# A change to a kernel

A Trainium2 kernel in raw Bass. Each change is traced through the code before it is run; then its result is given, and at the end why.

## The inputs

The reference program's inputs, by name, type and shape:

~~~text
x: float32 [1250, 512]
src: int32 [40000]
dst: int32 [40000]
edge_weight1: float32 [40000, 1]
L0_gnn_eps: float32 [4]
L0_gnn_We: float32 [4, 1, 512]
L0_gnn_be: float32 [4, 512]
L0_gnn_W1: float32 [4, 512, 512]
L0_gnn_b1: float32 [4, 512]
L0_gnn_gamma: float32 [4, 512]
L0_gnn_beta: float32 [4, 512]
L0_gnn_W2: float32 [4, 512, 512]
L0_gnn_b2: float32 [4, 512]
~~~

## The kernel

This version passes the check below. Parts that the changes do not touch are left out, as marked.

~~~python
import itertools
import numpy as np
import concourse.bass as bass
from concourse import mybir
from contextlib import ExitStack
def gnn_layers(nc, x_pad, src_t, src_late, dst_t, w_t, We, be, W1, W2, b2, vectors, eps, out):
    fp32 = mybir.dt.float32
    bf16 = mybir.dt.bfloat16
    fp32r = mybir.dt.float32r
    i32 = mybir.dt.int32
    u8 = mybir.dt.uint8
    fp16 = mybir.dt.float16
    ALU = mybir.AluOpType
    ACT = mybir.ActivationFunctionType
    P = 128
    L, D, _ = W1.shape
# ... lines 17 to 19 left out
    T_PAD = src_t.shape[1]
    EDGES = 32 * N
    WIN, RUN, MARGIN = 32, 4, 16
    PAIR = 16
    WINDOWS = PAIR // RUN
    STEP = 2 * PAIR
# ... lines 26 to 29 left out
    QUADS = STEP // 4
# ... lines 31 to 34 left out
    GUARD = 2 * P
    PLACED = HALF + 2 * MARGIN
    table = nc.dram_tensor("node_table", (N, D), fp32, kind="Internal").ap()
    def quads_of(pair, runs, tiles, sizes):
# ... lines 39 to 41 left out
        return [[(pair * PAIR + 4 * q + k, pair * PAIR + j, window[j]) for k, j in enumerate(turns[end - size:end])]
                for q, (size, end) in enumerate(zip(sizes, ends))]
# ... lines 44 to 57 left out
    LONG = 8
    LONG_A_STEP = STEP // LONG
    LONG_RUNS = LONG_A_STEP * len(SORTED)
    SORTED_TILES = LONG * LONG_RUNS
    NEAR_BLOCKS = [3, 4, 5, 6, 7, 8]
# ... lines 63 to 67 left out
    KEY_BITS, NODE_SHIFT = 17, 6
# ... lines 69 to 72 left out
    EXTRA_RUNS = slice(2 * LONG_A_STEP + 1, LONG_RUNS, LONG_A_STEP)
    TWO_RUNS = [slice(LONG_A_STEP + 1, LONG_A_STEP + 2), slice(LONG_A_STEP + 3, LONG_RUNS, LONG_A_STEP)]
    THIRDS = (LONG_RUNS - LONG_A_STEP) // 2
    EXTRAS = list(range(LONG_RUNS)[EXTRA_RUNS])
# ... lines 77 to 79 left out
    REST_TILES = LONG - 2
# ... lines 81 to 83 left out
    near_ws = nc.dram_tensor("near_ws", (P + len(EXTRAS), 2, P), fp32, kind="Internal").ap()
    near_srcs = nc.dram_tensor("near_srcs", (P + len(EXTRAS), P), u8, kind="Internal").ap()
    SOON = 2 * LONG_A_STEP
    SPREAD = ([(a, a + SOON) for a, _ in LANES_OF[0:2]],
              [(a + SOON, z) for a, z in LANES_OF[0:2]] + [LANES_OF[2], (P, P + len(EXTRAS))])
    SPREAD_AT = {lane: at for at, lane in enumerate(lane for group in SPREAD for a, z in group for lane in range(a, z))}
    LONG_WINDOWS = [0, 1, LONG, LONG + 1]
    def nears(run):
        return 3 if run in range(LONG_RUNS)[THREE_RUNS] or run in EXTRAS else 2
    IN_WINDOW = [[0, 3, 1, 2], [4, 5, 6, 7], [2, 0, 3, 1], [4, 5, 6, 7]]
    IN_FIRST = [[(2, 3, 2, 3), (0, 1, 5, 1), (5, 4, 0, 4), (6, 7, 6, 7)]] * 2
    def first_quads():
        return [[(4 * q + win, PAIR * (q // 4) + LONG * (win // 2) + IN_FIRST[q // 4][q % 4][win], win)
                 for win in range(WINDOWS)] for q in range(QUADS)]
    def sorted_quads():
        return [[(4 * q + win, PAIR * (q // 4) + LONG * (win // 2) + IN_WINDOW[win][q % 4], win)
                 for win in range(WINDOWS)] for q in range(QUADS)]
# ... lines 101 to 105 left out
    NEAR_TILES = [(i, q, slot, tile) for i in SORTED for q in range(QUADS)
# ... lines 107 to 109 left out
    def lane_of(k):
        i, _, _, tile = NEAR_TILES[k]
        run = LONG_A_STEP * i + tile // LONG
        if tile % LONG == 2 and run in EXTRAS:
            return P + EXTRAS.index(run)
# ... lines 115 to 121 left out
    def made_at(l):
        places = {}
        for k, (i, q, _, _) in enumerate(NEAR_TILES):
            places.setdefault(max(QUADS * i + q - LEAD, -1), []).append(k)
# ... lines 126 to 134 left out
    ORDER = [BLOCKS - 1] + list(range(BLOCKS - 1))
# ... lines 136 to 143 left out
    ONEHOTS = 10
# ... lines 145 to 153 left out
    with ctx:
# ... lines 155 to 175 left out
        src_all = sb("src_all", [P, T_PAD], i32)
        def early(c, k, n=T_PAD):
            return hT[:, c, GUARD + k:GUARD + k + n]
        dst_all = early(0, C * P).bitcast(i32)
        w_all = early(1, C * P)
        rest = early(2, C * P)
        starts = early(3, C * P)
        def spare(slot, n, at=0):
            return rows[:, slot:slot + -(-(at + n) // D), :].rearrange("p s d -> p (s d)")[:, at:at + n]
        def by_run(k):
            return spare(6, SORTED_TILES, SORTED_TILES * k).rearrange("p (r j) -> p r j", j=LONG)
        def by_lane(k):
            return spare(2 * k, LONG * P).rearrange("p (j n) -> p j n", j=LONG)
        def lane_runs(array, lanes, times=1):
            a, z = lanes
            return array[:, :, a:z].rearrange("p j (t r) -> p j t r", t=times)
        def of_runs(array, runs, times=1):
            some = array[:, runs, :].rearrange("p r j -> p j r")
            return some.unsqueeze(2).to_broadcast([P, LONG, times, some.shape[2]])
        moves, keys, weights = by_lane(0), by_lane(1), by_lane(2)
        chosen = [by_run(c) for c in range(KINDS)]
        run_keys, moved, before_any, chosen_any, near_from = [by_run(KINDS + k) for k in range(5)]
        edge_at = spare(15, SORTED_TILES).rearrange("p (r j) -> p r j", j=LONG)
# ... lines 199 to 206 stand in the diff
            return hT[:, 1 + e % 3, GUARD:GUARD + (LONG - 1) * P].rearrange("p (j n) -> p j n", n=P)
        src_fast = sb("src_fast", [P, T_PAD], i32)
        negw_fast = sb("negw_fast", [P, T_PAD])
        near = sb("near", [P, KINDS, LONG_RUNS, LONG], bf16)
        up_to = sb("up_to", [P, P], bf16)
        all_of = sb("all_of", [P, P], bf16)
        counts = sb("counts", [P, 2 + KINDS])
        near_src = sb("near_src", [P, P], u8)
        near_w = sb("near_w", [P, 2, P], fp32r)
        extra_src = sb("extra_src", [P, P], u8)
        extra_w = hT[:, 0, GUARD:GUARD + 2 * P].bitcast(fp32r).rearrange("p (v n) -> p v n", v=2)
        extra_key = sb("extra_key", [P, len(EXTRAS)], i32)
        extra_ints = sb("extra_ints", [P, 2, len(EXTRAS)], i32)
        extra_values = sb("extra_values", [P, 2, len(EXTRAS)])
        extra_edges = hT[:, 0, GUARD + 2 * P:GUARD + 2 * P + 2 * LONG * len(EXTRAS)].rearrange("p (e j v) -> p e j v", j=LONG, v=2)
        minus_place = hT[:, 0, GUARD + 3 * P:GUARD + 3 * P + LONG * len(EXTRAS)].rearrange("p (e j) -> p e j", j=LONG)
        minus_from = sb("minus_from", [P, 1])
        run_delta = sb("run_delta", [P, LONG_RUNS])
        within = sb("within", [P, SORTED_TILES], i32)
        node_in = sb("node_in", [P, 2])
# ... lines 227 to 238 left out
        ident = sb("ident", [P, P])
# ... lines 240 to 246 left out
        flag = sb("flag", [1, 1], i32)
# ... lines 248 to 267 left out
        src_one = sb("src_one", [P, 1], i32)
# ... lines 269 to 274 left out
        pair_ps = [pb(f"pair_ps{h}", [P, D]) for h in range(2)]
        uT_ps = pb("uT_ps", [P, C, P])
        h_ps = pb("h_ps", [P, C, P])
        y_ps = [pb(f"y_ps{b}", [P, D]) for b in range(3)]
        cols_ps = y_ps[2][:, P:2 * P]
        node_ps = y_ps[2][:, 2 * P:2 * P + BLOCKS]
        base_ps = h_ps[:, :, :].rearrange("p c n -> p (c n)")[:, 0:T_PAD]
        turned_uT = uT_ps[:, :, :].rearrange("p c n -> p (c n)")
        extra_ps = y_ps[0][:, 0:2 * len(EXTRAS)].rearrange("p (e v) -> p e v", v=2)
        extra_turned_ps = h_ps[:, 0:2, :]
        w_ps = h_ps[:, 0, 0:6]
        w_sum_ps = h_ps[:, 0, 8:11]
        before_ps = [bank[:, a:a + SORTED_TILES].rearrange("p (r j) -> p r j", j=LONG)
                     for bank, a in ((y_ps[0], 0), (y_ps[1], 0), (pair_ps[0], 0))]
        bad_ps = h_ps[:, :, :].rearrange("p c n -> p (c n)")[:, T_PAD:T_PAD + 2 + KINDS]
        node_in_ps = y_ps[2][:, 2 * P + BLOCKS:2 * P + BLOCKS + 2]
# ... lines 291 to 294 left out
        x_loaded = [sem(f"x_loaded{k}") for k in range(BLOCKS // 2)]
        dst_loaded = sem("dst_loaded")
        w_loaded = sem("w_loaded")
        src_loaded = sem("src_loaded")
        be_loaded = sem("be_loaded")
        We_loaded = sem("We_loaded")
        iotas = sem("iotas")
        cleared = sem("cleared")
        prep = sem("prep")
        row_ready = sem("row_ready")
        base_spread = sem("base_spread")
        place_ready = sem("place_ready")
        w_onehot_ready = [sem(f"w_onehot_ready{h}") for h in range(2)]
        w_summed = [sem(f"w_summed{h}") for h in range(2)]
        negw_ready = sem("negw_ready")
        w_copied = sem("w_copied")
        bad_counted = sem("bad_counted")
        bad_summed = sem("bad_summed")
        w_shifted = sem("w_shifted")
        w_placed = sem("w_placed")
        w_sum_ready = sem("w_sum_ready")
# ... lines 316 to 326 stand in the diff
        We_hi_ready = sem("We_hi_ready")
        We_rows = sem("We_rows")
        extra_places_ready = sem("extra_places_ready")
        extra_squared = sem("extra_squared")
        extra_onehot_ready = sem("extra_onehot_ready")
        extra_summed = sem("extra_summed")
        extra_kept = sem("extra_kept")
        extra_parted = sem("extra_parted")
        extra_split = sem("extra_split")
        extra_turned = sem("extra_turned")
        extra_hi_ready = sem("extra_hi_ready")
        extra_src_ready = sem("extra_src_ready")
        extra_w_ready = sem("extra_w_ready")
        tile_ready = sem("tile_ready")
        near_src_written = sem("near_src_written")
        src_spread = [sem(f"src_spread{g}") for g in range(len(SPREAD))]
        consts_ready = sem("consts_ready")
        src_onehot_ready = sem("src_onehot_ready")
        tile_gathered = sem("tile_gathered")
        hi_ready = sem("hi_ready")
        lo_ready = sem("lo_ready")
# ... lines 348 to 356 left out
        landed = [sem(f"landed{q}") for q in range(QUADS)]
        v_ready = [sem(f"v_ready{q}") for q in range(QUADS)]
        quad_summed = [sem(f"quad_summed{q}") for q in range(QUADS)]
# ... lines 360 to 410 left out
        def row_numbers(m):
            return hT[m:m + 1, :, ROW_GUARD:ROW_GUARD + ROW_PIECE].bitcast(i32)
# ... lines 413 to 416 left out
        def rest_of_last(l):
            return y_ps[TILES_A_LAYER % 2][:, 0:D // 2].rearrange("p (c n) -> p c n", n=P)
        def sums_of(c, l, i):
            return rest_of_last(l)[:, c - C // 2, :] if i == BLOCKS - 1 and c >= C // 2 else uT_ps[:, c, :]
        def last_h(c):
            return [h_ps[:, 0, :], pair_ps[0][:, 0:P], pair_ps[1][:, 0:P], uT_ps[:, 0, :]][c]
        SLOW_SUMS = 8
        def real_rows(b):
# ... lines 425 to 427 left out
            return [(a, z, b * P - MARGIN + a) for a, z in zip(cuts, cuts[1:])]
# ... lines 429 to 442 left out
        def fast_tiles(array):
            return array[:, 0:SORTED_TILES].rearrange("p (r j) -> p r j", j=LONG)
        def by_turn(bank, at, n):
            return bank[:, at:at + n * P].rearrange("p (j n) -> p n j", j=n)
        turned_src = by_turn(pair_ps[0], 0, 4), by_turn(y_ps[1], 0, 2)
        turned_rows = by_turn(pair_ps[1], 0, 4), by_turn(y_ps[1], 2 * P, 2)
        turned_w = by_turn(y_ps[0], 0, 4), by_turn(turned_uT, 0, 2)
# ... lines 450 to 452 left out
        def placings(turned):
            first, last = turned
# ... lines 455 to 466 left out
        def y_half(h):
            return y_ps[(BLOCKS - 1 + h) % 3][:, HALVES[h]]
# ... lines 469 to 473 left out
        def hi_part(k):
            b = ORDER[k]
            if b in NEAR_BLOCKS:
                nc.scalar.copy(table_parts[0:USED, 0, b - NEAR_BLOCKS[0], :], table_stage(b)[0:USED, :]).then_inc(hi_ready, 1)
        def lo_part(k, layer):
            b = ORDER[k]
            if b in NEAR_BLOCKS:
                at = b - NEAR_BLOCKS[0]
                nc.vector.wait_ge(hi_ready, PARTS_A_LAYER * layer + parts_done(k))
                nc.vector.tensor_tensor(table_parts[0:USED, 1, at, :], table_stage(b)[0:USED, :], table_parts[0:USED, 0, at, :],
# ... lines 484 to 487 left out
        def _(sp):
# ... lines 489 to 512 left out
            def load_w_rows(l, k):
                if k >= ONEHOTS:
                    sp.wait_ge(tile_gathered, TILES_A_LAYER * l + k + 1 - ONEHOTS)
                at = 2 * (k % ONEHOTS)
                if k >= len(w_rows):
                    sp.wait_ge(w_rows[k % len(w_rows)], w_rows_count(l, k - len(w_rows)))
                sp.dma_start(src_onehot[USED:P, at:at + 2, :].bitcast(fp32),
# ... lines 520 to 543 left out
            def spread_src(g):
                for a, z in SPREAD[g]:
                    at = SPREAD_AT[a]
                    sp.dma_start(src_bc[0:USED, at:at + z - a, :].rearrange("q b p -> q (b p)"),
                                 near_srcs[a:z, :].rearrange("(o b) p -> o (b p)", o=1).to_broadcast(
                                     [USED, (z - a) * P])).then_inc(src_spread[g], 16)
            sp.wait_ge(sort_act, NEAR_SRC_READY)
            sp.dma_start(near_srcs[0:P, :], near_src[:, :]).then_inc(near_src_written, 16)
# ... lines 552 to 555 left out
            sp.dma_start(near_srcs[P:P + len(EXTRAS), :], extra_src[0:len(EXTRAS), :]).then_inc(near_src_written, 16)
            sp.wait_ge(sort_dve, NEAR_W_READY)
            sp.dma_start(near_ws[0:P, :, :], near_w[:, :, :].bitcast(fp32)).then_inc(near_w_written, 16)
            sp.wait_ge(extra_w_ready, 1)
            sp.dma_start(near_ws[P:P + len(EXTRAS), :, :],
                         extra_w[0:len(EXTRAS), :, :].bitcast(fp32)).then_inc(near_w_written, 16)
# ... lines 562 to 617 left out
        def _(pool):
# ... lines 619 to 629 left out
            nc.gpsimd.memset(hT[:, :, 0:GUARD], 0.0).then_inc(cleared, 1)
            def gather_quad(q, i, early):
                for slot, tile, _ in STEPS[i][q]:
                    if tile in ELSEWHERE[i] or is_early(i, tile) != early:
                        continue
                    t = STEP * i + tile
                    nc.gpsimd.indirect_dma_start(
                        rows[:, slot, :], None, table[:, :],
                        bass.IndirectOffsetOnAxis(src_fast[:, t:t + 1], 0)).then_inc(landed[q], 16)
            pool.wait_ge(flag_ready, 1)
            slow = pool.value_load(flag[0:1, 0:1], min_val=0, max_val=1)
            def layer_begins(l):
                for g in range(len(WRITTEN)):
                    pool.wait_ge(table_written[g], written_count(g, l + 1))
                pool.wait_ge(x_updated, BLOCKS * l + 1)
            def gather_early(l):
                for q in range(QUADS):
                    pool.wait_ge(quad_summed[q], BLOCKS * l + 1)
                pool.wait_ge(table_written[0], written_count(0, l + 1))
                pool.wait_ge(lo_ready, PARTS_A_LAYER * l + parts_done(WRITTEN[0] - 1))
# ... lines 650 to 658 stand in the diff
                for l in range(L):
                    gather_early(l)
                    layer_begins(l)
                    pool.wait_ge(lo_ready, PARTS_A_LAYER * (l + 1))
                    for q in range(QUADS):
                        gather_quad(q, 0, False)
                    for i in range(1, BLOCKS):
                        for q in range(QUADS):
                            pool.wait_ge(quad_summed[q], BLOCKS * l + i + 1)
                            gather_quad(q, i, False)
            with pool.Else():
                for l in range(L):
                    layer_begins(l)
                    with pool.Fori(0, T) as t:
                        pool.wait_ge(slow_cols, T * l + t + 1)
                        pool.sem_inc(slow_waited, 1)
                        nc.gpsimd.indirect_dma_start(
                            rows[:, 0, :], None, table[:, :],
                            bass.IndirectOffsetOnAxis(src_one[:, 0:1], 0)).then_inc(slow_landed, 16)
                    pool.nop()
        @block.scalar
        def _(act):
            def keep_consts():
                nc.scalar.copy(cols_ps, cols[:, 0:P])
                nc.scalar.copy(node_in_ps, node_in[:, :]).then_inc(consts_ready, 1)
# ... lines 684 to 686 left out
            nc.scalar.copy(We_ps[:, :], We_bc[:, :]).then_inc(We_ready, 1)
            act.wait_ge(sort_dve, WEIGHTS_READY)
            negw_runs = fast_tiles(negw_all)
            all_runs = slice(0, LONG_RUNS)
            nc.scalar.copy(lane_runs(weights, (0, 3 * LONG_RUNS), 3), of_runs(negw_runs, all_runs, 3))
            nc.scalar.copy(lane_runs(weights, LANES_OF[2]), of_runs(negw_runs, THREE_RUNS))
            nc.scalar.copy(lane_runs(weights, EARLY_LANES), of_runs(negw_runs, FIRST_RUNS)).then_inc(sort_act, 1)
            def keep_lanes(to, banks, turned_at):
                for h, bank in enumerate(banks):
                    act.wait_ge(sort_pe, turned_at + h)
                    nc.scalar.copy(to[:, h * D:(h + 1) * D], bank[:, :]).then_inc(sort_act, 1)
            keep_lanes(lane_keys, pair_ps, KEYS_TURNED)
            keep_lanes(lane_moves, y_ps[0:2], MOVES_TURNED)
            keep_lanes(lanes[:, 1, :].bitcast(fp32), pair_ps, WEIGHTS_TURNED)
            nc.scalar.copy(We_hi[0:1, :], We_bc[0:1, :]).then_inc(We_hi_ready, 1)
            def make_extra_onehot(e):
                if e == 0:
                    act.wait_ge(extra_places_ready, 1)
                if e >= 3:
                    act.wait_ge(extra_summed, e - 2)
                for j in range(LONG - 1):
                    last = nc.scalar.activation(extra_onehot(e)[:, j, :], cols[:, 0:P], ACT.Square,
                                                bias=minus_place[:, e, j:j + 1])
                last.then_inc(extra_squared, 1)
                act.wait_ge(extra_squared, e + 1)
                nc.scalar.activation(extra_onehot(e), extra_onehot(e), ACT.Relu, scale=-1.0,
                                     bias=1.0).then_inc(extra_onehot_ready, 1)
            for k in range(BLOCKS):
                if k < len(EXTRAS):
                    make_extra_onehot(k)
                act.wait_ge(staged, k + 1)
                hi_part(k)
# ... lines 719 to 736 stand in the diff
            def copy_w(b):
                act.wait_ge(w_summed[0], b + 2)
                act.wait_ge(w_summed[1], b + 2)
                for h in range(2):
                    nc.scalar.mul(pair_w[:, h, :], w_ps[:, 3 * h:3 * h + 3], -1.0).then_inc(w_copied, 1)
            def next_w(b):
                act.wait_ge(w_copied, 2 * b)
                nc.scalar.copy(pair_w[:, 2, :], pair_w[:, 1, :]).then_inc(w_shifted, 1)
                act.wait_ge(w_shifted, b)
                copy_w(b)
            def scale_u(n, i):
                if n:
                    act.wait_ge(u_turned, n)
                nc.scalar.activation(u[:, :], x_now[:, i, :], ACT.Identity, scale=eps1[:, 0:1]).then_inc(u_scaled, 1)
            def slow_scale_u(n, i):
                act.wait_ge(block_summed, n + 1)
                nc.scalar.copy(w_sum_cur[:, :], w_sum[:, bass.ds(i, 1)])
                nc.scalar.activation(u[:, :], x_now[:, bass.ds(i, 1), :].rearrange("p o d -> p (o d)"),
                                     ACT.Identity, scale=eps1[:, 0:1]).then_inc(u_scaled, 1)
            def copy_pair(h, n, summed, value):
                act.wait_ge(block_summed, n + 1)
                act.wait_ge(summed, value)
                nc.scalar.copy(pair_sb[:, h, :], pair_ps[h][:, :]).then_inc(pair_copied[h], 1)
            def make_tiles(l, place):
                for k in MADE[l].get(place, []):
# ... lines 762 to 769 left out
                    nc.scalar.activation(rows[:, slot, :], y_ps[k % 2][:, :], ACT.Relu).then_inc(tile_ready, 1)
            def finish_block(n):
                act.wait_ge(block_summed, n + 2)
                act.wait_ge(h_summed, n + 1)
                nc.scalar.copy(uT[:, :, :], uT_ps[:, :, :]).then_inc(uT_copied, 1)
            def finish_h(n, i):
                act.wait_ge(h_summed, n + 2)
                at = P * i + GUARD - MARGIN
                for c in range(C):
                    last = nc.scalar.activation(hT[:, c, at:at + P], h_ps[:, c, :], ACT.Identity,
                                                bias=vec[:, 0, c:c + 1])
                last.then_inc(h_copied, 1)
            def slow_finish_h(n, i):
                act.wait_ge(h_summed, n + 2)
                for c in range(C):
                    last = nc.scalar.activation(
                        hT[:, c:c + 1, bass.ds(P * i + GUARD - MARGIN, P)].rearrange("p o n -> p (o n)"),
                        h_ps[:, c, :], ACT.Identity, bias=vec[:, 0, c:c + 1])
# ... lines 788 to 790 left out
            def layer_begins(l):
                act.wait_ge(vectors_loaded, VECTORS * (l + 1))
                nc.scalar.activation(eps1[:, :], eps_cur[:, :], ACT.Identity, bias=1.0).then_inc(eps_ready, 1)
                act.wait_ge(eps_ready, l + 1)
            def edges(l):
                for i in range(BLOCKS):
                    n = BLOCKS * l + i
                    first = QUADS * i
# ... lines 799 to 815 left out
                    if 0 < i:
                        finish_block(n - 1)
                        nc.scalar.copy(carry[:, :], pair_sb[:, 1, :]).then_inc(carry_copied, 1)
# ... lines 819 to 828 left out
                nc.scalar.copy(pair_sb[:, 1, 0:D // 2], pair_ps[1][:, 0:D // 2]).then_inc(pair_copied[1], 1)
                nc.scalar.copy(pair_sb[:, 1, D // 2:D], pair_ps[1][:, D // 2:D]).then_inc(rest_copied, 1)
                act.wait_ge(half_block_summed, l + 1)
                act.wait_ge(h_summed, n + 1)
                nc.scalar.copy(uT[:, 0:C // 2, :], uT_ps[:, 0:C // 2, :]).then_inc(half_uT_copied, 1)
                act.wait_ge(h_copied, n + 1)
                nc.scalar.activation(unread[:, :], eps_col[:, :], ACT.Sqrt)
            def slow_edges(l):
                act.wait_ge(src_loaded, 16)
                act.wait_ge(negw_ready, 1)
                with act.Fori(0, T) as t:
                    act.wait_ge(slow_done, T * l + t + 1)
                    nc.scalar.copy(src_one[:, :], src_all[:, bass.ds(t, 1)])
                    nc.scalar.copy(row_one[:, :], row_all[:, bass.ds(t, 1)])
                    nc.scalar.copy(negw_one[:, :], negw_all[:, bass.ds(t, 1)]).then_inc(slow_cols, 1)
# ... lines 844 to 848 left out
            def dense(l):
                def std_of(g):
                    f = GROUPS[g]
                    act.wait_ge(var_ready, C * l + f.stop)
                    nc.scalar.activation(std[:, f], mv[:, f, 1], ACT.Sqrt, bias=eps_col[:, 0:1]).then_inc(std_ready, 1)
                def bn_relu(b, c):
                    at = GUARD - MARGIN + P * b
                    nc.scalar.activation(hT[:, c, at:at + P], hT[:, c, at:at + P], ACT.Relu,
                                         bias=bn_bias[:, c:c + 1], scale=bn_scale[:, c:c + 1]).then_inc(hr_ready, 1)
# ... lines 858 to 869 left out
                def prepare_layer():
                    act.wait_ge(We_loaded, 16 * (l + 2))
                    nc.scalar.copy(We_ps[:, :], We_bc[:, :]).then_inc(We_ready, 1)
                    nc.scalar.copy(We_hi[0:1, :], We_bc[0:1, :]).then_inc(We_hi_ready, 1)
                relu_places = [0] + list(range(AHEAD, BLOCKS))
                if l == L - 1:
                    def ln_std_of(k):
                        b = ORDER[k]
                        act.wait_ge(ln_var_ready, k + 1)
                        nc.scalar.activation(ln_std[:, b:b + 1], ln_mv[:, b, 1:2], ACT.Sqrt,
                                             bias=eps_col[:, 0:1]).then_inc(ln_std_ready, 1)
# ... lines 881 to 917 left out
        def _(dve):
# ... lines 919 to 935 left out
            nc.vector.tensor_scalar(ident[:, :], cols[:, 0:P], part[:, 0:1], None, ALU.is_equal)
            then_wait(nc.vector.tensor_scalar(within[:, :], src_all[:, 0:SORTED_TILES], float(MARGIN), None, ALU.add))
            nc.vector.memset(near[:, :, :, :], 0.0)
            then_wait(nc.vector.tensor_scalar(within[:, :], within[:, :], P - 1, None, ALU.bitwise_and))
# ... lines 940 to 956 left out
            nc.vector.scalar_tensor_tensor(near[:, 2, FIRST_RUNS, :], sorted_src[:, FIRST_RUNS, :], float(P * 4 - MARGIN),
                                           early_from, ALU.is_lt, ALU.add).then_inc(sort_dve, 1)
            then_wait(nc.vector.tensor_scalar(minus_from[:, :], part[:, :], float(LONG_A_STEP), None, ALU.is_lt))
            for low, op in ((LANES_OF[1][0], ALU.is_ge), (LANES_OF[1][0], ALU.is_ge),
                            (LANES_OF[1][0] + LONG_A_STEP, ALU.is_lt), (LANES_OF[2][0], ALU.is_ge)):
                then_wait(nc.vector.scalar_tensor_tensor(minus_from[:, :], part[:, :], float(low), minus_from[:, :], op, ALU.add))
            then_wait(nc.vector.tensor_scalar(minus_from[:, :], minus_from[:, :], float(-2 * P), float(2 * P - kind_from(0)),
                                              ALU.mult, ALU.add))
            nc.vector.tensor_copy(src_fast[:, :], src_all[:, :]).then_inc(sort_dve, 1)
# ... lines 966 to 987 left out
            for g, (a, z) in enumerate(zip(SHORT_RUNS, SHORT_RUNS[1:] + [T_PAD - whole])):
# ... lines 989 to 1001 left out
            dve.wait_ge(sort_pe, BEFORE_COUNTED)
# ... lines 1003 to 1033 left out
            then_wait(nc.vector.scalar_tensor_tensor(run_keys[:, :, :], sorted_src, float(1 << NODE_SHIFT), run_keys[:, :, :],
# ... lines 1035 to 1038 left out
            nc.vector.tensor_copy(lane_runs(keys, EARLY_LANES), of_runs(run_keys, FIRST_RUNS)).then_inc(sort_dve, 1)
            def make_onehot(to, at, tiles):
                return nc.vector.tensor_tensor(
                    to, cols_ps[:, 0:WIN].unsqueeze(1).to_broadcast([P, tiles, WIN]),
                    local_all[:, at:at + tiles].unsqueeze(2).to_broadcast([P, tiles, WIN]), ALU.is_equal)
            def make_src_onehot(l, k):
# ... lines 1045 to 1049 left out
                at = 2 * (k % ONEHOTS)
                nodes = node_in_ps if k >= FIRST_MATCHED else node_in[:, :]
                nc.vector.tensor_tensor(
                    src_onehot[0:USED, at:at + 2, :], nodes[0:USED, :].unsqueeze(2).to_broadcast([USED, 2, P]),
# ... lines 1054 to 1060 left out
            dve.sem_inc(sort_dve, 1)
            nc.vector.tensor_copy(negw_fast[:, :], negw_all[:, :]).then_inc(sort_dve, 1)
# ... lines 1063 to 1065 left out
            for m, (c, runs, size) in enumerate(PARTED):
                of_kind = (THIRDS + len(EXTRAS) if (c, runs) == (2, LATER_RUNS) else len(range(LONG_RUNS)[runs])) * size
# ... lines 1068 to 1073 left out
            for g, at in enumerate(windows):
                last = nc.vector.tensor_scalar(place_in[at, :], part[at, :], float(-WIN * g), None, ALU.add)
            then_wait(last)
            nc.vector.scalar_tensor_tensor(mask[:, :], node[:, :], float(N), mask_lo[:, :], ALU.is_lt, ALU.mult)
            for g, at in enumerate(windows):
                pairs = 2 * len(SORTED)
                for a, z, begins in ((0, pairs, LONG_WINDOWS), (pairs, 2 * BLOCKS - 1, RUNS)):
                    nc.vector.tensor_scalar(target[at, a:z], base_ps[at, PAIR * a + begins[g]:PAIR * z:PAIR],
                                            place_in[at, 0:1], None, ALU.add)
                first = whole + SHORT_RUNS[g]
                last = nc.vector.tensor_scalar(target[at, 2 * BLOCKS - 1:2 * BLOCKS], base_ps[at, first:first + 1],
                                               place_in[at, 0:1], None, ALU.add)
# ... lines 1086 to 1095 left out
                dve.wait_ge(w_placed, b + 1)
                return nc.vector.tensor_reduce(w_sum[:, b:b + 1], w_sum_ps, mybir.AxisListType.X, ALU.add)
            dve.sem_inc(negw_ready, 1)
            def move_lanes(k):
                shift = 1 << k
                end = LONG * P - shift
                then_wait(nc.vector.tensor_scalar(lane_mask[:, 0:end], lanes[:, 0, shift:shift + end],
                                                  shift << KEY_BITS, None, ALU.bitwise_and))
                then_wait(nc.vector.copy_predicated(
                    lanes[:, :, 0:end], lane_mask[:, 0:end].unsqueeze(1).to_broadcast([P, 2, end]),
                    lanes[:, :, shift:shift + end]))
            dve.wait_ge(sort_act, WEIGHTS_KEPT + 1)
            then_wait(nc.vector.scalar_tensor_tensor(lanes[:, 0, :], lane_moves[:, :], KEY_BITS, lane_keys[:, :],
                                                     ALU.logical_shift_left, ALU.bitwise_or))
            dve.wait_ge(be_loaded, 16)
            for k, b in enumerate(ORDER):
                dve.wait_ge(x_loaded[b // 2], 16)
                nc.vector.tensor_tensor(table_stage(b), x_now[:, b, :], be_bc[:, :], ALU.add).then_inc(staged, 1)
                if k < MOVES:
                    move_lanes(k)
# ... lines 1116 to 1122 stand in the diff
            nc.vector.tensor_scalar(extra_ints[:, 0, :], extra_key[:, :], NODE_SHIFT,
                                    (1 << KEY_BITS - NODE_SHIFT) - 1, ALU.logical_shift_right, ALU.bitwise_and)
            nc.vector.tensor_scalar(extra_ints[:, 1, :], extra_key[:, :], (1 << NODE_SHIFT) - 1, None,
                                    ALU.bitwise_and).then_inc(extra_parted, 1)
            dve.wait_ge(extra_parted, 1)
            nc.vector.tensor_copy(extra_values[:, 0, :], extra_ints[:, 0, :]).then_inc(extra_split, 1)
            dve.wait_ge(sort_act, NEAR_W_BEGUN)
            nc.vector.scalar_tensor_tensor(near_w[:, 1, :], lanes[:, 1, 0:P].bitcast(fp32), -0.5,
                                           near_w[:, 0, :], ALU.mult, ALU.subtract).then_inc(sort_dve, 1)
            dve.wait_ge(extra_hi_ready, 1)
            nc.vector.tensor_scalar(extra_src[0:len(EXTRAS), :], extra_turned_ps[0:len(EXTRAS), 0, :], float(-kind_from(2)), None,
                                    ALU.add).then_inc(extra_src_ready, 1)
            nc.vector.scalar_tensor_tensor(extra_w[0:len(EXTRAS), 1, :], extra_turned_ps[0:len(EXTRAS), 1, :], -0.5,
                                           extra_w[0:len(EXTRAS), 0, :], ALU.mult, ALU.subtract).then_inc(extra_w_ready, 1)
            dve.wait_ge(We_hi_ready, 1)
            nc.vector.tensor_tensor(We_lo[0:1, :], We_bc[0:1, :], We_hi[0:1, :], ALU.subtract).then_inc(We_parts_ready, 1)
            for k in (BLOCKS - 2, BLOCKS - 1):
                lo_part(k, 0)
            dve.wait_ge(row_numbers_loaded, 16 * C * len(ROW_TILES))
            places = hT[0:len(ROW_TILES), :, ROW_GUARD:ROW_GUARD + ROW_PIECE].bitcast(i32)
# ... lines 1143 to 1146 left out
            dve.wait_ge(sort_act, NEGW_FAST_READY)
            local_runs = fast_tiles(local_all)
            for runs, tiles, values in placings(turned_rows):
                nc.vector.tensor_copy(local_runs[:, runs, tiles], values)
# ... lines 1151 to 1162 left out
            dve.sem_inc(sort_dve, 1)
            def split_w(b):
                left = negw_fast[:, STEP * b:STEP * (b + 1)]
# ... lines 1166 to 1170 left out
            def messages(q, l, i):
                dve.wait_ge(landed[q], landed_count(q, l, i))
                for slot, tile, _ in STEPS[i][q]:
# ... lines 1174 to 1181 left out
                    last = nc.vector.scalar_tensor_tensor(rows[:, slot, :], We_ps[:, :], negw_fast[:, t:t + 1], row,
# ... lines 1183 to 1223 left out
            def edge_step(l, i):
                n = BLOCKS * l + i
                for h in range(2):
# ... lines 1227 to 1229 left out
                    for q in range(4 * h, 4 * h + 4):
                        for k in MATCHED[l].get(QUADS * i + q, []):
# ... lines 1232 to 1261 left out
            def edges(l):
                if l == 0:
                    for k in MATCHED[l][-1]:
                        make_src_onehot(l, k)
                    dve.wait_ge(sort_act, NEGW_FAST_READY)
# ... lines 1267 to 1290 left out
            def slow_edges(l):
# ... lines 1292 to 1304 left out
                with dve.Fori(0, T) as t:
# ... lines 1306 to 1312 left out
                    for b in range(BLOCKS):
# ... lines 1314 to 1318 left out
                        nc.vector.tensor_tensor(sums[:, b, :], sums[:, b, :], y_ps[0][:, :],
# ... lines 1320 to 1338 left out
            def dense(l):
                dve.wait_ge(added_loaded, ADDED * (l + 1))
                def add_b2(k, b):
                    dve.wait_ge(y_summed, BLOCKS * l + k + 1)
                    nc.vector.tensor_tensor(y_stage(b), y_ps[k % 3][:, :], b2_bc[:, :], ALU.add).then_inc(y_added, 1)
# ... lines 1344 to 1411 left out
        def _(pe):
            pe.wait_ge(sort_dve, NEAR_READY)
# ... lines 1414 to 1418 left out
            last.then_inc(sort_pe, 1)
# ... lines 1420 to 1423 left out
            def lanes_at(array):
                return lambda j: array[:, j, :]
            def turn_lanes(banks, tile_of):
                for h, bank in enumerate(banks):
                    for j in range(C):
                        last = nc.tensor.matmul(bank[:, j * P:(j + 1) * P], tile_of(C * h + j), ident[:, :],
                                                start=True, stop=True, is_transpose=True)
                    last.then_inc(sort_pe, 1)
            pe.wait_ge(sort_dve, MOVES_READY)
            turn_lanes(pair_ps, lanes_at(keys))
            turn_lanes(y_ps[0:2], lanes_at(moves))
            pe.wait_ge(sort_act, KEYS_KEPT + 1)
            turn_lanes(pair_ps, lanes_at(weights))
            def turn_values(bank, array, a, z):
                for j in range(a, z):
                    last = nc.tensor.matmul(bank[:, (j - a) * P:(j - a + 1) * P], array[:, j * P:(j + 1) * P],
                                            ident[:, :], start=True, stop=True, is_transpose=True)
                last.then_inc(sort_pe, 1)
            pe.wait_ge(sort_act, MOVES_KEPT + 1)
            for e in range(len(EXTRAS)):
                pe.wait_ge(extra_onehot_ready, e + 1)
                for j in range(LONG - 1):
                    last = nc.tensor.matmul(extra_ps[:, e, :], extra_onehot(e)[:, j, :], extra_edges[:, e, j, :],
# ... lines 1447 to 1465 stand in the diff
                if b:
                    pe.wait_ge(w_sum_ready, b)
                    pe.wait_ge(w_copied, 2 * b)
                    pe.wait_ge(h_copied, b)
                for h in range(2):
                    pe.wait_ge(w_onehot_ready[h], b + 1)
                    tiles, firsts, lasts = tiles_of(
                        [[t for t in quad if not is_near(b, t[1])] for quad in STEPS[b]], h)
                    for t in tiles:
                        _, tile, win = t
                        j = tile - h * PAIR
                        last = nc.tensor.matmul(w_ps[WIN * win:WIN * (win + 1), 3 * h:3 * h + 3],
                                                onehot_bf(h)[:, j, :], w_parts_cur[:, tile, :],
                                                start=t in firsts, stop=t in lasts)
                    last.then_inc(w_summed[h], 1)
            def place_w(b):
                pe.wait_ge(w_copied, 2 * b + 2)
                pe.wait_ge(place_ready, b + 1)
                nc.tensor.matmul(w_sum_ps, place0(b, P), pair_w[:, 0, :], start=True, stop=False, skip_group_check=True)
                if b:
                    nc.tensor.matmul(w_sum_ps[0:PLACED - HALF, :], place1(b - 1, HALF, PLACED), pair_w[:, 2, :],
                                     start=False, stop=False, skip_group_check=True)
                nc.tensor.matmul(w_sum_ps[HALF:P, :], place1(b, 0, HALF), pair_w[:, 1, :],
                                 start=False, stop=True, skip_group_check=True).then_inc(w_placed, 1)
            def sum_quad(q, l, i):
                h, quad = q // 4, STEPS[i][q]
                _, firsts, lasts = tiles_of(STEPS[i], h)
                pe.wait_ge(v_ready[q], BLOCKS * l + i + 1)
                if any(is_near(i, tile) for _, tile, _ in quad):
                    pe.wait_ge(tile_ready, TILES_A_LAYER * l + near_through(i, q))
                for t in quad:
                    slot, tile, win = t
                    last = nc.tensor.matmul(pair_ps[h][WIN * win:WIN * (win + 1), :],
                                            onehot[:, h, tile - h * PAIR, :], rows[:, slot, :],
                                            start=t in firsts, stop=t in lasts)
                last.then_inc(quad_summed[q], 1)
            def edge_step(l, i):
                n = BLOCKS * l + i
                final = i == BLOCKS - 1
                for q in range(QUADS):
                    if q % 4 == 0:
# ... lines 1507 to 1518 stand in the diff
                    if q == 0 and l == 0 and i == 0:
                        sum_w(0)
                    if q == 1 and l == 0:
                        place_w(i)
                    if q == 3 and final:
                        open_block(n, l, i, True)
                    if q == 4 and final:
                        add_first_pair(n, l, i)
                    if q == 6 and not final and l == 0:
                        sum_w(i + 1)
            def gather_tiles(l, place):
                for k in MADE[l].get(place, []):
                    pe.wait_ge(src_onehot_ready, TILES_A_LAYER * l + k + 1)
                    pe.wait_ge(w_rows[k % len(w_rows)], w_rows_count(l, k))
                    if k == 0:
                        pe.wait_ge(lo_ready, PARTS_A_LAYER * (l + 1))
                        pe.wait_ge(We_rows, 64 * (l + 1))
                        if l:
                            pe.wait_ge(y_added, BLOCKS * l)
                    if k > 1:
                        pe.wait_ge(tile_ready, TILES_A_LAYER * l + k - 1)
                    for part, b in PLACES:
                        last = nc.tensor.matmul(y_ps[k % 2][:, :], src_onehot[:, 2 * (k % ONEHOTS) + b, :],
                                                table_parts[:, part, 2 * pair_of(k) + b, :],
                                                start=(part, b) == PLACES[0], stop=(part, b) == PLACES[-1])
                    last.then_inc(tile_gathered, 1)
            def open_block(n, l, i, pairs):
# ... lines 1546 to 1548 left out
                for c, f in enumerate(chunks):
                    to = sums_of(c, l, i) if pairs else uT_ps[:, c, :]
                    last = nc.tensor.matmul(to, u[:, f], ident[:, :],
                                            start=(c == 0 or pairs and i == BLOCKS - 1 and c == C // 2),
                                            stop=not pairs, is_transpose=True, skip_group_check=True)
# ... lines 1554 to 1611 left out
            def edges(l):
                gather_tiles(l, -1)
                for i in range(BLOCKS):
                    edge_step(l, i)
                idle_products(y_ps[1 - TILES_A_LAYER % 2][:, :], GAP)
                close_last(BLOCKS * l + i, l, i)
                product_last(BLOCKS * l + i, l, i)
            def slow_edges(l):
                with pe.Fori(0, T) as t:
                    for b in range(BLOCKS):
                        pe.wait_ge(slow_onehot, BLOCKS * (T * l + t) + b + 1)
                        nc.tensor.matmul(y_ps[0][:, :], onehot_block, rows[:, 1, :],
# ... lines 1624 to 1627 left out
            def dense(l):
                idle_products(y_ps[0][:, :], WARM)
                pe.wait_ge(W2_loaded, 16 * C * (l + 1))
                for k, (m, c) in enumerate(HR_ORDER[:-C]):
                    if m < AHEAD:
                        pe.wait_ge(hr_ready, C * BLOCKS * l + k + 1)
                    elif c == 0:
# ... lines 1635 to 1637 left out
                    at = GUARD - MARGIN + P * ORDER[m]
                    last = nc.tensor.matmul(y_ps[m % 3][:, :], hT[:, c, at:at + P], W2_sb[:, c, :],
# ... lines 1640 to 1643 left out
                at = GUARD - MARGIN + P * ORDER[-1]
                for h, f in enumerate(HALVES):
                    pe.wait_ge(y_added, BLOCKS * (l + 1) - 3 + h)
                    for c in range(C):
                        last = nc.tensor.matmul(y_half(h), hT[:, c, at:at + P], W2_sb[:, c, f],
# ... lines 1649 to 1660 left out
def kernel(**inputs):
    import concourse.bacc as bacc
    from concourse.bass_utils import run_bass_kernel_spmd
    P, STEP, MARGIN = 128, 32, 16
    x = np.asarray(inputs["x"])
    N, D = x.shape
# ... lines 1667 to 1669 left out
    def padded(a, size, fill, before=0):
# ... lines 1671 to 1699 left out
~~~

## The check

Each version is built for the chip and then run in the instruction-level simulator with its race detector on. The run must end, and the outputs must be finite and agree with the reference within bounds. A version can fail by a data race, a semaphore race, a deadlock, NaN or inf, wrong values, a read of memory that it has not written, or a refusal by the build. The simulator fills memory that was never written with NaN and refuses most reads of bytes that still belong to an earlier tile. The race detector takes semaphore waits and drains, with what follows from them, as order. Queue order serves between TensorE's matmuls and transposes, except in the row-tile case below; on another engine it does not order a compute instruction's write after an earlier compute instruction's read, whatever the distance. It also counts as data races, when nothing orders them, two engines on one PSUM bank and 32-partition quadrant, reads included; two matmuls from different row tiles of one tiling mode into one bank and quadrant; and two Pool instructions in which different Q7 cores both read or both write the same 16 partitions, the cores being counted from each operand's start partition. A wait on an engine's compute instruction covers its earlier compute instructions. Most reads of SBUF or PSUM bytes last written under another tensor's name are refused, padding included.

## Change 1, to the kernel above

~~~diff
--- before.py
+++ after.py
@@ -199,8 +199,8 @@
         lane_keys, lane_moves = spare(11, LONG * P).bitcast(i32), spare(13, LONG * P).bitcast(i32)
         lane_mask = spare(26, LONG * P).bitcast(i32)
         lanes = rows[:, 28:32, :].bitcast(i32).rearrange("p (w s) d -> p w (s d)", w=2)
-        lane_ints = spare(0, 2 * REST_TILES * P).bitcast(i32).rearrange("p (v n) -> p v n", v=2)
-        lane_values = spare(3, 2 * REST_TILES * P).rearrange("p (v n) -> p v n", v=2)
+        lane_ints = spare(6, 2 * REST_TILES * P).bitcast(i32).rearrange("p (v n) -> p v n", v=2)
+        lane_values = spare(9, 2 * REST_TILES * P).rearrange("p (v n) -> p v n", v=2)
         We_hi = carry[:, :].bitcast(fp32r)
         We_lo = uT[:, :, :].rearrange("p c n -> p (c n)").bitcast(fp32r)
         def extra_onehot(e):
@@ -316,11 +316,11 @@
         sort_dve = sem("sort_dve")
         sort_pe = sem("sort_pe")
         sort_act = sem("sort_act")
-        NEAR_READY, SRC_BEGUN, MOVES_READY, WEIGHTS_READY, NEGW_BEGUN, LANES_MOVED, NEAR_W_READY, ROWS_PLACED = range(1, 9)
+        NEAR_READY, SRC_BEGUN, MOVES_READY, WEIGHTS_READY, NEGW_BEGUN, SRC_MOVED, LANES_MOVED, NEAR_W_READY, ROWS_PLACED = range(1, 10)
         BEFORE_COUNTED, KEYS_TURNED, MOVES_TURNED, WEIGHTS_TURNED = 1, 2, 4, 6
         SRC_TURNED, ROWS_TURNED, NEGW_TURNED, LAST_TURNED = range(8, 12)
-        KEYS_KEPT, MOVES_KEPT, WEIGHTS_KEPT, VALUES_READY, NEAR_SRC_READY, NEAR_W_BEGUN, SRC_FAST_READY, NEGW_FAST_READY = (
-            2, 4, 6, 8, 9, 10, 11, 12)
+        KEYS_KEPT, MOVES_KEPT, WEIGHTS_KEPT = 2, 4, 6
+        SRC_VALUES_READY, NEAR_SRC_READY, VALUES_READY, NEAR_W_BEGUN, SRC_FAST_READY, NEGW_FAST_READY = range(8, 14)
         near_w_written = sem("near_w_written")
         w_rows = [sem(f"w_rows{k}") for k in range(ONEHOTS // 2)]
         We_parts_ready = sem("We_parts_ready")
@@ -650,9 +650,13 @@
                 if l:
                     pool.wait_ge(x_updated, BLOCKS * (l - 1) + WRITTEN[0] + 1)
                 else:
+                    pool.wait_ge(sort_act, SRC_FAST_READY)
+                for q in (0, 4):
+                    gather_quad(q, 0, True)
+                if not l:
                     pool.wait_ge(sort_act, NEGW_FAST_READY)
                     pool.wait_ge(sort_dve, NEAR_W_READY)
-                for q in range(QUADS):
+                for q in (2, 6):
                     gather_quad(q, 0, True)
             pool.wait_ge(sort_dve, SRC_BEGUN)
             with pool.If(slow == 0):
@@ -719,18 +723,22 @@
             act.wait_ge(extra_summed, len(EXTRAS))
             nc.scalar.copy(extra_key[:, :], extra_ps[:, :, 0])
             nc.scalar.copy(extra_values[:, 1, :], extra_ps[:, :, 1]).then_inc(extra_kept, 1)
-            act.wait_ge(sort_dve, LANES_MOVED)
-            nc.scalar.copy(lane_values, lane_ints).then_inc(sort_act, 1)
-            nc.scalar.activation(near_src[:, :], lane_ints[:, 0, 0:P], ACT.Identity,
-                                 bias=minus_from[:, 0:1]).then_inc(sort_act, 1)
-            nc.scalar.mul(near_w[:, 0, :], lanes[:, 1, 0:P].bitcast(fp32), -0.5).then_inc(sort_act, 1)
-            act.wait_ge(extra_turned, 1)
-            nc.scalar.mul(extra_w[0:len(EXTRAS), 0, :], extra_turned_ps[0:len(EXTRAS), 1, :], -0.5).then_inc(extra_hi_ready, 1)
-            act.wait_ge(sort_pe, LAST_TURNED)
-            for array, turned in ((src_fast, turned_src), (negw_fast, turned_w)):
+            def place_lanes(array, turned, turned_at):
+                act.wait_ge(sort_pe, turned_at)
                 for runs, tiles, values in placings(turned):
                     last = nc.scalar.copy(fast_tiles(array)[:, runs, tiles], values)
                 last.then_inc(sort_act, 1)
+            act.wait_ge(sort_dve, SRC_MOVED)
+            nc.scalar.copy(lane_values[:, 0, :], lane_ints[:, 0, :]).then_inc(sort_act, 1)
+            nc.scalar.activation(near_src[:, :], lane_ints[:, 0, 0:P], ACT.Identity,
+                                 bias=minus_from[:, 0:1]).then_inc(sort_act, 1)
+            act.wait_ge(sort_dve, LANES_MOVED)
+            nc.scalar.copy(lane_values[:, 1, :], lane_ints[:, 1, :]).then_inc(sort_act, 1)
+            nc.scalar.mul(near_w[:, 0, :], lanes[:, 1, 0:P].bitcast(fp32), -0.5).then_inc(sort_act, 1)
+            place_lanes(src_fast, turned_src, SRC_TURNED)
+            act.wait_ge(extra_turned, 1)
+            nc.scalar.mul(extra_w[0:len(EXTRAS), 0, :], extra_turned_ps[0:len(EXTRAS), 1, :], -0.5).then_inc(extra_hi_ready, 1)
+            place_lanes(negw_fast, turned_w, LAST_TURNED)
             act.wait_ge(cleared, 1)
             for loaded in x_loaded:
                 act.wait_ge(loaded, 16)
@@ -1116,7 +1124,8 @@
                 if k > 1:
                     lo_part(k - 2, 0)
             nc.vector.tensor_scalar(lane_ints[:, 0, :], lanes[:, 0, 0:REST_TILES * P], NODE_SHIFT,
-                                    (1 << KEY_BITS - NODE_SHIFT) - 1, ALU.logical_shift_right, ALU.bitwise_and)
+                                    (1 << KEY_BITS - NODE_SHIFT) - 1, ALU.logical_shift_right,
+                                    ALU.bitwise_and).then_inc(sort_dve, 1)
             nc.vector.tensor_scalar(lane_ints[:, 1, :], lanes[:, 0, 0:REST_TILES * P], (1 << NODE_SHIFT) - 1, None,
                                     ALU.bitwise_and).then_inc(sort_dve, 1)
             dve.wait_ge(extra_kept, 1)
@@ -1447,19 +1456,25 @@
                                             start=(j == 0), stop=(j == LONG - 2))
                 last.then_inc(extra_summed, 1)
             values = [lane_values[:, 0, :], lane_values[:, 1, :], lanes[:, 1, :].bitcast(fp32)]
+            def turn_last(bank, at, array):
+                for j in range(2):
+                    last = nc.tensor.matmul(bank[:, at + j * P:at + (j + 1) * P], array[:, (4 + j) * P:(5 + j) * P],
+                                            ident[:, :], start=True, stop=True, is_transpose=True)
+                return last
+            pe.wait_ge(sort_act, SRC_VALUES_READY)
+            turn_last(y_ps[1], 0, values[0])
+            turn_values(pair_ps[0], values[0], 0, 4)
             pe.wait_ge(extra_split, 1)
             for v in range(2):
                 last = nc.tensor.matmul(extra_turned_ps[0:len(EXTRAS), v, :], extra_values[:, v, :], ident[:, :],
                                         start=True, stop=True, is_transpose=True)
             last.then_inc(extra_turned, 1)
             pe.wait_ge(sort_act, VALUES_READY)
-            for bank, array in zip((pair_ps[0], pair_ps[1], y_ps[0]), values):
-                turn_values(bank, array, 0, 4)
-            for bank, at, array in zip((y_ps[1], y_ps[1], turned_uT), (0, 2 * P, 0), values):
-                for j in range(2):
-                    last = nc.tensor.matmul(bank[:, at + j * P:at + (j + 1) * P], array[:, (4 + j) * P:(5 + j) * P],
-                                            ident[:, :], start=True, stop=True, is_transpose=True)
-            last.then_inc(sort_pe, 1)
+            turn_values(pair_ps[1], values[1], 0, 4)
+            turn_values(y_ps[0], values[2], 0, 4)
+            turn_last(turned_uT, 0, values[2])
+            pe.wait_ge(sort_act, SRC_FAST_READY)
+            turn_last(y_ps[1], 2 * P, values[1]).then_inc(sort_pe, 1)
             pe.wait_ge(sort_dve, ROWS_PLACED)
             pe.wait_ge(sort_act, NEGW_FAST_READY)
             def sum_w(b):
@@ -1507,12 +1522,16 @@
                         pe.wait_ge(pair_copied[q // 4], n + 1)
                         pe.wait_ge(onehot_ready, 2 * n + q // 4 + 1)
                     sum_quad(q, l, i)
-                    gather_tiles(l, QUADS * i + q)
+                    if final:
+                        gather_tiles(l, QUADS * i + q)
+                    elif q % 2:
+                        gather_tiles(l, QUADS * i + q - 1)
+                        gather_tiles(l, QUADS * i + q)
                     if 0 < i:
-                        if q == 0:
+                        if q == (0 if final else 1):
                             open_block(n - 1, l, i - 1, True)
                             add_first_pair(n - 1, l, i - 1)
-                        if q == (1 if final else 2):
+                        if q == 1:
                             close_block(n - 1, i - 1)
                         if q == (2 if final else 3):
                             product_h(n - 1, l, i - 1)
~~~

### Trace

1. The diff, hunk by hunk.
 - `lane_ints` moves from `rows` slot 0 to slot 6, and `lane_values` from slot 3 to slot 9.
 - `SRC_MOVED` joins the `sort_dve` counts, and the `sort_act` counts are renumbered.
 - Pool's early gather is split into quads 0 and 4, then 2 and 6, each pair with its own waits.
 - ScalarE copies the two value planes separately, and places `src_fast` before the extras.
 - VectorE's first `lane_ints` instruction now increments `sort_dve`.
 - PE turns the source plane early, into `y_ps[1]` columns 0 to 255 and `pair_ps[0]`. The row tail waits for `SRC_FAST_READY`.
 - PE's `edge_step` gathers tiles in pairs on odd quads, and opens and closes the earlier block at q 1.

2. Sizes. `keep_lanes` cuts LONG*P = 1024 into two pieces of D, so D = 512. `REST_TILES` = 6, so each array has 2*6*128 = 1536 columns, or three slots. The ints take slots 6-8 and the values 9-11. `lane_keys`, `spare(11, LONG * P)`, takes 11-12, so slot 11 is shared.

3. Is `lane_keys` still live? VectorE reads it in the `logical_shift_left` instruction, before the moves. ScalarE's `lane_values` writes reach slot 11 only through `lane_values[:, 1, :]`, after `act.wait_ge(sort_dve, LANES_MOVED)`. A wait on a VectorE instruction covers its earlier ones, so the read is ordered before the write. Both are views of `rows`, so the name rule is met.

4. Are the `by_run` arrays in slots from 6 still read when the ints are written? The keys copy that reads `run_keys` increments `sort_dve` to `MOVES_READY` = 3. PE waits for that, ScalarE waits for PE, and VectorE waits for `WEIGHTS_KEPT + 1`. Every `move_lanes` step also ends in `then_wait`. Any `by_run` read that VectorE issued earlier is therefore ordered before the `lane_ints` write.

5. `sort_dve`: 1 near, 2 `src_fast`, 3 keys, 4 the bare `sem_inc`, 5 `negw_fast`, 6 first ints, 7 second ints, 8 `near_w`, 9 rows placed. `range(1, 10)` gives these nine.

6. `sort_act`: 1 weights, then 2-3, 4-5 and 6-7 from `keep_lanes`, 8 source values, 9 `near_src`, 10 other values, 11 `near_w` plane 0, 12 `src_fast`, 13 `negw_fast`. `range(8, 14)` agrees. ScalarE makes all of them in order, so no wait can be met by a stray increment.

7. `sort_pe`: `turn_values` on source, rows and weights makes 8, 9 and 10, and the final `turn_last` makes 11. The early `turn_last(y_ps[1], 0, values[0])` has no increment of its own. It precedes the matmul carrying count 8, and PE matmuls complete in program order, as the Trainium skill's TensorE page says. `SRC_TURNED` covers it.

8. Does the preparation deadlock? PE needs 8 from ScalarE, which needs `sort_dve` 6. ScalarE reaches 10 and 11 from `sort_dve` 7 alone, and 12 from `sort_pe` 8. PE meanwhile needs `extra_split`: VectorE gives it after `extra_kept`, which ScalarE made before its `SRC_MOVED` wait. Then PE needs 10, then 12. ScalarE's `extra_turned` wait follows 12, and PE raises that before waiting for 10. `sort_pe` 11 then releases 13. The chain has no cycle.

9. PSUM banks. Could PE write while ScalarE reads the source? ScalarE reads `pair_ps[0]` and `y_ps[1]`; PE then writes h_ps, `pair_ps[1]`, `y_ps[0]` and uT_ps. The one later write into `y_ps[1]` follows `pe.wait_ge(sort_act, SRC_FAST_READY)`. The Trainium skill's PSUM page says colliding accesses are not arbitrated, so that wait is essential. VectorE reads rows from `y_ps[1]` only after `NEGW_FAST_READY`, behind `LAST_TURNED`.

10. Was dropping the `extra_split` wait ahead of the source turn harmful? `extra_ps` lies in `y_ps[0]`, which the source turn does not touch. `sort_act` 8 also covers ScalarE's `extra_ps` copies. `y_ps[0]` is overwritten only after count 10.

11. Early gathers. `first_quads` puts quad q in slots 4q to 4q+3: quad 0 in 0-3, quad 4 in 16-19, quad 2 in 8-11, quad 6 in 24-27. Old `moves` and `keys` in slots 0-3 were read by PE before `sort_pe` 5, and `SRC_FAST_READY` follows `sort_pe` 8. Had the ints stayed in slot 0, quad 0 would race; the relocation removes that. Quad 2 overwrites slots 8-11. The last PE read of `lane_values` is count 11, ScalarE waits for it before 13, and Pool waits for 13. Quad 6 covers `lane_mask` (26-27), whose moves precede `NEAR_W_READY`.

12. Slots 16-19 have no visible spare user. A hidden one such as `table_stage` cannot be excluded, but the unchanged `table_written[0]` and `lo_ready` waits stand before these gathers. `src_fast` is complete at 12.

13. Does an odd quad hold an early tile? `is_early` is left out. If it did, `landed` would fall short. IN_FIRST gives even quads tiles 2, 3, 4 and some 5 and 0, while tile 5 of window 2 lies in quad 1. Nothing printed makes that one early.

14. PE block loop. For i = 0, q 0 sums only; q 1 sums, then gathers places 0 and 1. Middle i: q 1 then opens and closes block n-1, q 3 gathers 2 and 3 and does `product_h`. Final i: each q gathers its own place, with open at q 0 and close at q 1 as before. All eight places are visited once, in order.

15. Could late gathering deadlock? Place p even is now gathered after `sum_quad` p+1, so `LEAD` must exceed 1; its value is left out. `gather_tiles` needs tile k-2 ready. In IN_WINDOW an ordinary quad holds at most two near tiles (q%4 = 0: tiles 0 and 2), so an odd place that gathers such a quad's tiles needs only earlier places' tiles finished. ScalarE makes those in place order.

16. Could closing at q 1 instead of 2 starve ScalarE? Fewer gathers now precede `close_block`, so `finish_block` is freed sooner in PE order. ScalarE must have copied pair 1 before making place 2; those lines are left out. The final step already closed at q 1. VectorE's one-hots have ten buffers, so a one-quad delay is small against them.

17. Weighing. Preparation counts, banks and slots all close on printed waits. The riskiest new access is quad 2 gathering over `lane_values` in slots 9-11; `pool.wait_ge(sort_act, NEGW_FAST_READY)` closes it. What remains is a possible hang through `LEAD`, the ScalarE order, or an early tile in an odd quad. No printed line supports one, so the forecast is a pass.

Verdict before the run: it passes the check (chance of passing: 77 in 100).

### Result

The version passed the check. It also gave the right result on a Trainium2 chip.

## Why change 1 passed

A near version failed with a data race:

~~~text
PsumBankConflict: PSUM bank conflict (core 0): Activation READ(y_ps1) and the earlier PE WRITE(y_ps1) both use PSUM bank 6, partitions 0-31, and nothing orders them: the earlier instruction is PE instruction #117 and engine Activation is only synchronized with PE instructions through #105.
Prior Instruction I-17577 :  PE Matmult out=[dt.float32@y_ps1_set+384:[[512, 128], [1, 128]]] in=[dt.float32@ident_set:[[128, 128], [1, 128]], dt.float32@rows_set+6016:[[16384, 128], [1, 128]]] start_tensor_calc=True stop_tensor_calc=True is_transpose=True tile_size=(128, 128) tile_position=(0, 0) 
[cut]
~~~

From that version to this one:

~~~diff
--- before.py
+++ after.py
@@ -1473,6 +1473,7 @@
             turn_values(pair_ps[1], values[1], 0, 4)
             turn_values(y_ps[0], values[2], 0, 4)
-            turn_last(y_ps[1], 2 * P, values[1])
-            turn_last(turned_uT, 0, values[2]).then_inc(sort_pe, 1)
+            turn_last(turned_uT, 0, values[2])
+            pe.wait_ge(sort_act, SRC_FAST_READY)
+            turn_last(y_ps[1], 2 * P, values[1]).then_inc(sort_pe, 1)
             pe.wait_ge(sort_dve, ROWS_PLACED)
             pe.wait_ge(sort_act, NEGW_FAST_READY)
~~~

The easiest break is in `y_ps[1]`, one PSUM bank shared by the last source tiles (columns 0-255) and the last row tiles (columns 256-511). After the change ScalarE reads the source tiles with `place_lanes(src_fast, turned_src, SRC_TURNED)`, ordered after only the source turn, while PE goes on turning. The line that holds it is `pe.wait_ge(sort_act, SRC_FAST_READY)` before `turn_last(y_ps[1], 2 * P, values[1])`.

The near version lacks that wait. Its message names the Activation read of `y_ps1` and PE's write at +384, which is 2*128 + 128, the second row tile. The operand offset 6016 agrees: 9*512 + 768 + 5*128. PE is at #117 against #105: 2 extra transposes, 4 + 4 `turn_values` and 2 from `turn_last` make 12. So #105 is the end of the source turn.

Disjoint columns do not help. The Trainium skill's PSUM page says a TensorE write and a ScalarE read collide on one bank and quadrant, unarbitrated, and the message enforces the same rule. The kernel before the change was protected by `act.wait_ge(sort_pe, LAST_TURNED)` ahead of both placements.

The trace in hindsight. The forecast was right, and step 9 decided it: it names the wait and the collision it prevents.

Step 11 is false in "Had the ints stayed in slot 0, quad 0 would race". On the printed lines, ScalarE's reads of the ints end by `sort_act` 10. PE's reads of source values in slot 3 end by `sort_pe` 8, which ScalarE awaits before 12. Pool waits for 12 before gathering quad 0, so the old slots would be ordered too (not run).

The recounts of steps 2 and 5 to 7 hold; the message's 512 and 16384 strides agree with step 2.

Steps 12, 13, 15 and 16 rested on left-out lines: `table_stage`, `is_early`, `LEAD` and ScalarE's order. The pass settles those doubts for this version; the near run does not address them.

To carry over. When one wait for a whole set of PSUM transposes is split so that a reader starts earlier, check each later PE write into a bank that reader still uses, even at disjoint columns, and find the wait that holds that write back.
